# First version of a raw-Bass DLRM tower: gathers, pairwise dots by Gram matrices and a three-layer perceptron, batched in engine loops

A Trainium2 kernel in raw Bass, reviewed for correctness before it was run.

## The reference

~~~python
import numpy as np
import jax
import jax.numpy as jnp
def _softmax(x, axis=-1):
    return jax.nn.softmax(x, axis=axis)
def _gelu(x):
    return jax.nn.gelu(x, approximate=True)
def _silu(x):
    return jax.nn.silu(x)
def _sigmoid(x):
    return jax.nn.sigmoid(x)
def _layernorm(x, axis=-1, eps=1e-05):
    m = jnp.mean(x, axis=axis, keepdims=True)
    v = jnp.var(x, axis=axis, keepdims=True)
    return (x - m) / jnp.sqrt(v + eps)
def _scatter_add(tgt, idx, src, axis=0):
    return tgt.at[idx].add(src)
def _segment_sum(src, seg, n):
    return jax.ops.segment_sum(src, seg, n)
kernel_name = 'mk_dlrm_tower_d1_rec_r8_db30f1'
def setup_inputs(seed: int=0):
    np.random.seed(seed)
    _w = jnp.asarray
    def _rec_inputs():
        import jax
        import jax.numpy as jnp
        _tk = jax.random.key(seed)
        dense_ctx = jax.random.normal(jax.random.fold_in(_tk, 190), (512, 16), jnp.float32)
        ids = jnp.stack([jax.random.randint(jax.random.fold_in(_tk, 200 + f), (512,), 0, v, jnp.int32) for f, v in enumerate([1000, 1250, 1000, 1000, 1000, 1000, 1000, 12500, 1250, 1250, 1000, 12500, 1250, 1000, 1000, 1250, 1250, 1000, 1250, 1250, 1000, 12500, 1000, 1000, 1250, 1000, 1000, 12500, 1000, 1250, 1000, 1000])], axis=1)
        tbl_0 = 0.05 * jax.random.normal(jax.random.fold_in(_tk, 500 + 0), (1000, 256), jnp.float32)
        tbl_1 = 0.05 * jax.random.normal(jax.random.fold_in(_tk, 500 + 1), (1250, 256), jnp.float32)
        tbl_2 = 0.05 * jax.random.normal(jax.random.fold_in(_tk, 500 + 2), (1000, 256), jnp.float32)
        tbl_3 = 0.05 * jax.random.normal(jax.random.fold_in(_tk, 500 + 3), (1000, 256), jnp.float32)
        tbl_4 = 0.05 * jax.random.normal(jax.random.fold_in(_tk, 500 + 4), (1000, 256), jnp.float32)
        tbl_5 = 0.05 * jax.random.normal(jax.random.fold_in(_tk, 500 + 5), (1000, 256), jnp.float32)
        tbl_6 = 0.05 * jax.random.normal(jax.random.fold_in(_tk, 500 + 6), (1000, 256), jnp.float32)
        tbl_7 = 0.05 * jax.random.normal(jax.random.fold_in(_tk, 500 + 7), (12500, 256), jnp.float32)
        tbl_8 = 0.05 * jax.random.normal(jax.random.fold_in(_tk, 500 + 8), (1250, 256), jnp.float32)
        tbl_9 = 0.05 * jax.random.normal(jax.random.fold_in(_tk, 500 + 9), (1250, 256), jnp.float32)
        tbl_10 = 0.05 * jax.random.normal(jax.random.fold_in(_tk, 500 + 10), (1000, 256), jnp.float32)
        tbl_11 = 0.05 * jax.random.normal(jax.random.fold_in(_tk, 500 + 11), (12500, 256), jnp.float32)
        tbl_12 = 0.05 * jax.random.normal(jax.random.fold_in(_tk, 500 + 12), (1250, 256), jnp.float32)
        tbl_13 = 0.05 * jax.random.normal(jax.random.fold_in(_tk, 500 + 13), (1000, 256), jnp.float32)
        tbl_14 = 0.05 * jax.random.normal(jax.random.fold_in(_tk, 500 + 14), (1000, 256), jnp.float32)
        tbl_15 = 0.05 * jax.random.normal(jax.random.fold_in(_tk, 500 + 15), (1250, 256), jnp.float32)
        tbl_16 = 0.05 * jax.random.normal(jax.random.fold_in(_tk, 500 + 16), (1250, 256), jnp.float32)
        tbl_17 = 0.05 * jax.random.normal(jax.random.fold_in(_tk, 500 + 17), (1000, 256), jnp.float32)
        tbl_18 = 0.05 * jax.random.normal(jax.random.fold_in(_tk, 500 + 18), (1250, 256), jnp.float32)
        tbl_19 = 0.05 * jax.random.normal(jax.random.fold_in(_tk, 500 + 19), (1250, 256), jnp.float32)
        tbl_20 = 0.05 * jax.random.normal(jax.random.fold_in(_tk, 500 + 20), (1000, 256), jnp.float32)
        tbl_21 = 0.05 * jax.random.normal(jax.random.fold_in(_tk, 500 + 21), (12500, 256), jnp.float32)
        tbl_22 = 0.05 * jax.random.normal(jax.random.fold_in(_tk, 500 + 22), (1000, 256), jnp.float32)
        tbl_23 = 0.05 * jax.random.normal(jax.random.fold_in(_tk, 500 + 23), (1000, 256), jnp.float32)
        tbl_24 = 0.05 * jax.random.normal(jax.random.fold_in(_tk, 500 + 24), (1250, 256), jnp.float32)
        tbl_25 = 0.05 * jax.random.normal(jax.random.fold_in(_tk, 500 + 25), (1000, 256), jnp.float32)
        tbl_26 = 0.05 * jax.random.normal(jax.random.fold_in(_tk, 500 + 26), (1000, 256), jnp.float32)
        tbl_27 = 0.05 * jax.random.normal(jax.random.fold_in(_tk, 500 + 27), (12500, 256), jnp.float32)
        tbl_28 = 0.05 * jax.random.normal(jax.random.fold_in(_tk, 500 + 28), (1000, 256), jnp.float32)
        tbl_29 = 0.05 * jax.random.normal(jax.random.fold_in(_tk, 500 + 29), (1250, 256), jnp.float32)
        tbl_30 = 0.05 * jax.random.normal(jax.random.fold_in(_tk, 500 + 30), (1000, 256), jnp.float32)
        tbl_31 = 0.05 * jax.random.normal(jax.random.fold_in(_tk, 500 + 31), (1000, 256), jnp.float32)
        _rk = jax.random.fold_in(_tk, 7)
        W_top1 = 0.0441942 * jax.random.normal(jax.random.fold_in(_tk, 801), (512, 512), jnp.float32)
        W_top2 = 0.0441942 * jax.random.normal(jax.random.fold_in(_tk, 802), (512, 256), jnp.float32)
        W_top3 = 0.0625 * jax.random.normal(jax.random.fold_in(_tk, 803), (256, 1), jnp.float32)
        b_top1 = jnp.zeros((512,), jnp.float32)
        b_top2 = jnp.zeros((256,), jnp.float32)
        return (dense_ctx, ids, tbl_0, tbl_1, tbl_2, tbl_3, tbl_4, tbl_5, tbl_6, tbl_7, tbl_8, tbl_9, tbl_10, tbl_11, tbl_12, tbl_13, tbl_14, tbl_15, tbl_16, tbl_17, tbl_18, tbl_19, tbl_20, tbl_21, tbl_22, tbl_23, tbl_24, tbl_25, tbl_26, tbl_27, tbl_28, tbl_29, tbl_30, tbl_31, W_top1, b_top1, W_top2, b_top2, W_top3)
    dense_ctx, ids, tbl_0, tbl_1, tbl_2, tbl_3, tbl_4, tbl_5, tbl_6, tbl_7, tbl_8, tbl_9, tbl_10, tbl_11, tbl_12, tbl_13, tbl_14, tbl_15, tbl_16, tbl_17, tbl_18, tbl_19, tbl_20, tbl_21, tbl_22, tbl_23, tbl_24, tbl_25, tbl_26, tbl_27, tbl_28, tbl_29, tbl_30, tbl_31, W_top1, b_top1, W_top2, b_top2, W_top3 = _rec_inputs()
    def _L0_rec_setup():
        import jax, jax.numpy as jnp
        import numpy as np
        B, N, D = (1024, 32, 256)
        key = jax.random.key(seed)
        x = jax.random.normal(key, (B, N, D), dtype=jnp.float32)
        return {'x': x}
    _L0_rec_all = _L0_rec_setup()
    _L0_rec_in = {k: v for k, v in _L0_rec_all.items() if k in ()}
    del _L0_rec_all
    return {'dense_ctx': dense_ctx, 'ids': ids, 'tbl_0': tbl_0, 'tbl_1': tbl_1, 'tbl_2': tbl_2, 'tbl_3': tbl_3, 'tbl_4': tbl_4, 'tbl_5': tbl_5, 'tbl_6': tbl_6, 'tbl_7': tbl_7, 'tbl_8': tbl_8, 'tbl_9': tbl_9, 'tbl_10': tbl_10, 'tbl_11': tbl_11, 'tbl_12': tbl_12, 'tbl_13': tbl_13, 'tbl_14': tbl_14, 'tbl_15': tbl_15, 'tbl_16': tbl_16, 'tbl_17': tbl_17, 'tbl_18': tbl_18, 'tbl_19': tbl_19, 'tbl_20': tbl_20, 'tbl_21': tbl_21, 'tbl_22': tbl_22, 'tbl_23': tbl_23, 'tbl_24': tbl_24, 'tbl_25': tbl_25, 'tbl_26': tbl_26, 'tbl_27': tbl_27, 'tbl_28': tbl_28, 'tbl_29': tbl_29, 'tbl_30': tbl_30, 'tbl_31': tbl_31, 'W_top1': W_top1, 'b_top1': b_top1, 'W_top2': W_top2, 'b_top2': b_top2, 'W_top3': W_top3}
def reference(dense_ctx, ids, tbl_0, tbl_1, tbl_2, tbl_3, tbl_4, tbl_5, tbl_6, tbl_7, tbl_8, tbl_9, tbl_10, tbl_11, tbl_12, tbl_13, tbl_14, tbl_15, tbl_16, tbl_17, tbl_18, tbl_19, tbl_20, tbl_21, tbl_22, tbl_23, tbl_24, tbl_25, tbl_26, tbl_27, tbl_28, tbl_29, tbl_30, tbl_31, W_top1, b_top1, W_top2, b_top2, W_top3):
    import jax
    import jax.numpy as jnp
    def _L0_rec_ref(x):
        import jax, jax.numpy as jnp
        import numpy as np
        B, N, D = (1024, 32, 256)
        b, n, d = x.shape
        iu, ju = jnp.triu_indices(n, k=1)
        dots = jnp.einsum('bnd,bmd->bnm', x, x)
        return dots[:, iu, ju]
    e = jnp.stack([tbl_0[ids[:, 0]], tbl_1[ids[:, 1]], tbl_2[ids[:, 2]], tbl_3[ids[:, 3]], tbl_4[ids[:, 4]], tbl_5[ids[:, 5]], tbl_6[ids[:, 6]], tbl_7[ids[:, 7]], tbl_8[ids[:, 8]], tbl_9[ids[:, 9]], tbl_10[ids[:, 10]], tbl_11[ids[:, 11]], tbl_12[ids[:, 12]], tbl_13[ids[:, 13]], tbl_14[ids[:, 14]], tbl_15[ids[:, 15]], tbl_16[ids[:, 16]], tbl_17[ids[:, 17]], tbl_18[ids[:, 18]], tbl_19[ids[:, 19]], tbl_20[ids[:, 20]], tbl_21[ids[:, 21]], tbl_22[ids[:, 22]], tbl_23[ids[:, 23]], tbl_24[ids[:, 24]], tbl_25[ids[:, 25]], tbl_26[ids[:, 26]], tbl_27[ids[:, 27]], tbl_28[ids[:, 28]], tbl_29[ids[:, 29]], tbl_30[ids[:, 30]], tbl_31[ids[:, 31]]], axis=1)
    z = _L0_rec_ref(e)
    z = z.reshape(z.shape[0], -1)
    h = jnp.concatenate([z, dense_ctx], axis=1)
    h = jnp.maximum(h @ W_top1 + b_top1, 0.0)
    h = jnp.maximum(h @ W_top2 + b_top2, 0.0)
    y = h @ W_top3
    return y
_drawn_inputs = setup_inputs
def setup_inputs(seed=0):
    import zlib
    import numpy as np
    out = dict(_drawn_inputs(seed))
    spreads = {'b_top1': (0.0, 0.1), 'b_top2': (0.0, 0.1)}
    factors = {}
    for name, (base, spread) in spreads.items():
        noise = np.random.default_rng([zlib.crc32(name.encode()), seed]).standard_normal(out[name].shape)
        drawn = base * np.exp(spread * noise) if base else spread * noise
        out[name] = jnp.asarray(drawn.astype(out[name].dtype))
    for name, factor in factors.items():
        out[name] = (out[name] * factor).astype(out[name].dtype)
    return out
~~~

## The kernel

A first version; none has passed the check yet.

The kernel gathers 32 embeddings per sample from one concatenated table, four samples to a 128-partition tile. It transposes each tile on TensorE and forms all pairwise dots as a 128×128 Gram matrix. The four diagonal blocks are spread into `dots`, laid out so that a permuted, zero-padded `W_top1` turns the triangle selection into plain matmuls. Four of the five hand-synchronised engine programs loop over four batches of 128 samples, double-buffering transposes and Grams and computing each layer's ReLU tile as soon as its matmul group ends.

~~~python
import numpy as np
FIELDS = 32
DIM = 256
SAMPLES = 512
DENSE = 16
HIDDEN1 = 512
HIDDEN2 = 256
P = 128
SPG = P // FIELDS
BATCH = 128
BATCHES = SAMPLES // BATCH
GROUPS = BATCH // SPG
QUAD = 4
QUADS = GROUPS // QUAD
HALF = GROUPS // 2
CHUNKS = DIM // P
JO = FIELDS // SPG
M1 = HIDDEN1 // P
M2 = HIDDEN2 // P
def build_program(nc, tables, ids, limits, dense_t, w1_in, b1_in, w2_in, b2_in, w3_in, y_out):
    from contextlib import ExitStack
    import concourse.bass as bass
    import concourse.mybir as mybir
    fp32 = mybir.dt.float32
    int32 = mybir.dt.int32
    ALU = mybir.AluOpType
    ACT = mybir.ActivationFunctionType
    with ExitStack() as ctx:
        def sbuf(name, shape, dtype=fp32):
            return ctx.enter_context(nc.sbuf_tensor(name, shape, dtype))
        def psum(name, shape):
            return ctx.enter_context(nc.psum_tensor(name, shape, fp32))
        def sem(name):
            return ctx.enter_context(nc.semaphore(name))
        ids_sb = sbuf("ids_sb", [P, SAMPLES // SPG], int32)
        limits_sb = sbuf("limits_sb", [P, 2])
        rows = [sbuf(f"rows{h}", [P, HALF], int32) for h in range(2)]
        emb = sbuf("emb", [P, GROUPS, DIM])
        embT = sbuf("embT", [P, 2, CHUNKS, QUAD, P])
        dots = sbuf("dots", [P, JO, SAMPLES])
        ident = sbuf("ident", [P, P])
        w1 = sbuf("w1", [P, JO, HIDDEN1])
        w2 = sbuf("w2", [P, M1, HIDDEN2])
        w3 = sbuf("w3", [P, M2])
        b1 = sbuf("b1", [P, M1])
        b2 = sbuf("b2", [P, M2])
        h1T = sbuf("h1T", [P, M1, BATCH])
        h2T = sbuf("h2T", [P, M2, BATCH])
        y_sb = sbuf("y_sb", [1, SAMPLES])
        embT_ps = [[psum(f"embT_ps{r}{c}", [P, QUAD, P]) for c in range(CHUNKS)] for r in range(2)]
        gram_ps = [psum(f"gram_ps{r}", [P, QUAD, P]) for r in range(2)]
        h1_ps = psum("h1_ps", [P, M1, BATCH])
        h2_ps = psum("h2_ps", [P, M1, BATCH])
        ids_here = sem("ids_here")
        limits_here = sem("limits_here")
        dense_here = sem("dense_here")
        w1_here = sem("w1_here")
        w2_here = sem("w2_here")
        small_here = [sem(n) for n in ("w3_here", "b1_here", "b2_here")]
        pad_zeroed = sem("pad_zeroed")
        ident_zeroed = sem("ident_zeroed")
        ident_ready = sem("ident_ready")
        rows_ready = sem("rows_ready")
        emb_here = [sem(f"emb_here{n}") for n in range(QUADS)]
        transposed = sem("transposed")
        embT_dve = sem("embT_dve")
        embT_act = sem("embT_act")
        gram_done = sem("gram_done")
        dots_dve = sem("dots_dve")
        dots_act = sem("dots_act")
        h1_done = sem("h1_done")
        h1_ready = sem("h1_ready")
        h2_done = sem("h2_done")
        h2_ready = sem("h2_ready")
        y_done = sem("y_done")
        y_ready = sem("y_ready")
        stored = sem("stored")
        block = ctx.enter_context(nc.Block())
        ACT_S = (0,)
        DVE_S = (1, 2, 3)
        def spread(copy, k, n, s, q, *args):
            first = 1 if q == 0 else 0
            src = gram_ps[n % 2][FIELDS * s:FIELDS * (s + 1), :,
                                 FIELDS * s + JO * q + first:FIELDS * s + JO * (q + 1)]
            at = BATCH * k + GROUPS * s + QUAD * n
            dst = dots[FIELDS * q:FIELDS * (q + 1), first:JO, bass.ds(at, QUAD)]
            return copy(dst, src.rearrange("i g j -> i j g"), *args)
        @block.sync
        def _(sp):
            sp.dma_start(ids_sb[:, :], ids).then_inc(ids_here, 16)
            sp.dma_start(w1[:, :, :], w1_in).then_inc(w1_here, 16)
            sp.dma_start(w2[:, :, :], w2_in).then_inc(w2_here, 16)
            sp.wait_ge(pad_zeroed, 1)
            sp.dma_start(dots[0:DENSE, 0, :], dense_t).then_inc(dense_here, 16)
            sp.wait_ge(y_ready, BATCHES)
            sp.dma_start(y_out.rearrange("b a -> a b"), y_sb[:, :]).then_inc(stored, 16)
            sp.wait_ge(stored, 16)
        @block.gpsimd
        def _(pool):
            def gathers(k):
                for h in range(2):
                    pool.wait_ge(rows_ready, 2 * k + h + 1)
                    for g in range(HALF):
                        slot = h * HALF + g
                        pool.indirect_dma_start(
                            emb[:, slot, :], None, tables,
                            bass.IndirectOffsetOnAxis(rows[h][:, g:g + 1], 0),
                        ).then_inc(emb_here[slot // QUAD], 16)
            pool.wait_ge(ident_zeroed, 1)
            pool.affine_select(out=ident[:, :], in_=ident[:, :], compare_op=ALU.not_equal, fill=1.0,
                               base=0, pattern=[[-1, P]], channel_multiplier=1).then_inc(ident_ready, 1)
            with pool.Fori(0, BATCHES) as k:
                gathers(k)
        @block.scalar
        def _(act):
            act.dma_start(limits_sb[:, :], limits).then_inc(limits_here, 16)
            for s, dst, src in zip(small_here, (w3, b1, b2), (w3_in, b1_in, b2_in)):
                act.dma_start(dst[:, :], src).then_inc(s, 16)
            act.wait_ge(small_here[1], 16)
            act.wait_ge(small_here[2], 16)
            def take_embT(k, n):
                act.wait_ge(transposed, QUADS * k + n + 1)
                act.activation(embT[:, n % 2, 1, :, :], embT_ps[n % 2][1][:, :, :],
                               ACT.Copy).then_inc(embT_act, 1)
            def place_dots(k, n):
                act.wait_ge(gram_done, QUADS * k + n + 1)
                for s in ACT_S:
                    for q in range(SPG):
                        last = spread(act.activation, k, n, s, q, ACT.Copy)
                last.then_inc(dots_act, 1)
            def batch(k):
                take_embT(k, 0)
                for n in range(QUADS):
                    if n + 1 < QUADS:
                        take_embT(k, n + 1)
                    place_dots(k, n)
                for m in range(M1):
                    act.wait_ge(h1_done, M1 * k + m + 1)
                    act.activation(h1T[:, m, :], h1_ps[:, m, :], ACT.Relu,
                                   bias=b1[:, m:m + 1]).then_inc(h1_ready, 1)
                for m in range(M2):
                    act.wait_ge(h2_done, M2 * k + m + 1)
                    act.activation(h2T[:, m, :], h2_ps[:, m, :], ACT.Relu,
                                   bias=b2[:, m:m + 1]).then_inc(h2_ready, 1)
            with act.Fori(0, BATCHES) as k:
                batch(k)
        @block.vector
        def _(dve):
            dve.memset(ident[:, :], 0.0).then_inc(ident_zeroed, 1)
            dve.memset(dots[0:FIELDS, 0, :], 0.0).then_inc(pad_zeroed, 1)
            dve.wait_ge(ids_here, 16)
            dve.wait_ge(limits_here, 16)
            def stage_rows(k, h):
                dve.tensor_scalar(rows[h][:, :], ids_sb[:, bass.ds(GROUPS * k + HALF * h, HALF)],
                                  limits_sb[:, 0:1], limits_sb[:, 1:2],
                                  ALU.min, ALU.add).then_inc(rows_ready, 1)
            def take_embT(k, n):
                dve.wait_ge(transposed, QUADS * k + n + 1)
                dve.tensor_copy(embT[:, n % 2, 0, :, :], embT_ps[n % 2][0][:, :, :]).then_inc(embT_dve, 1)
            def place_dots(k, n):
                dve.wait_ge(gram_done, QUADS * k + n + 1)
                for s in DVE_S:
                    for q in range(SPG):
                        last = spread(dve.tensor_copy, k, n, s, q)
                last.then_inc(dots_dve, 1)
            def batch(k, more):
                take_embT(k, 0)
                for n in range(QUADS):
                    if n + 1 < QUADS:
                        take_embT(k, n + 1)
                    if more and n + 1 == HALF // QUAD:
                        stage_rows(k + 1, 0)
                    if more and n + 1 == QUADS - 1:
                        stage_rows(k + 1, 1)
                    place_dots(k, n)
                dve.wait_ge(y_done, k + 1)
                dve.tensor_copy(y_sb[0:1, bass.ds(BATCH * k, BATCH)], h2_ps[0:1, M2, :]).then_inc(y_ready, 1)
            stage_rows(0, 0)
            stage_rows(0, 1)
            with dve.Fori(0, BATCHES - 1) as k:
                batch(k, more=True)
            batch(BATCHES - 1, more=False)
        @block.tensor
        def _(pe):
            def transposes(k, n):
                pe.wait_ge(emb_here[n], 16 * QUAD * (k + 1))
                if n >= 2:
                    pe.wait_ge(embT_dve, QUADS * k + n - 1)
                    pe.wait_ge(embT_act, QUADS * k + n - 1)
                for c in range(CHUNKS):
                    for g in range(QUAD):
                        last = pe.transpose(embT_ps[n % 2][c][:, g, :],
                                            emb[:, QUAD * n + g, P * c:P * (c + 1)], ident[:, :])
                last.then_inc(transposed, 1)
            def gram(k, n):
                pe.wait_ge(embT_dve, QUADS * k + n + 1)
                pe.wait_ge(embT_act, QUADS * k + n + 1)
                if n >= 2:
                    pe.wait_ge(dots_dve, QUADS * k + n - 1)
                    pe.wait_ge(dots_act, QUADS * k + n - 1)
                for g in range(QUAD):
                    for c in range(CHUNKS):
                        e = embT[:, n % 2, c, g, :]
                        last = pe.matmul(gram_ps[n % 2][:, g, :], e, e,
                                         start=(c == 0), stop=(c == CHUNKS - 1))
                last.then_inc(gram_done, 1)
            def perceptron(k):
                pe.wait_ge(dots_dve, QUADS * (k + 1))
                pe.wait_ge(dots_act, QUADS * (k + 1))
                for m in range(M1):
                    for j in range(JO):
                        last = pe.matmul(h1_ps[:, m, :], w1[:, j, P * m:P * (m + 1)],
                                         dots[:, j, bass.ds(BATCH * k, BATCH)],
                                         start=(j == 0), stop=(j == JO - 1))
                    last.then_inc(h1_done, 1)
                pe.wait_ge(y_ready, k)
                for m in range(M2):
                    for c in range(M1):
                        if m == 0:
                            pe.wait_ge(h1_ready, M1 * k + c + 1)
                        last = pe.matmul(h2_ps[:, m, :], w2[:, c, P * m:P * (m + 1)], h1T[:, c, :],
                                         start=(c == 0), stop=(c == M1 - 1))
                    last.then_inc(h2_done, 1)
                for c in range(M2):
                    pe.wait_ge(h2_ready, M2 * k + c + 1)
                    last = pe.matmul(h2_ps[0:1, M2, :], w3[:, c:c + 1], h2T[:, c, :],
                                     start=(c == 0), stop=(c == M2 - 1))
                last.then_inc(y_done, 1)
            def batch(k):
                transposes(k, 0)
                for n in range(QUADS):
                    if n + 1 < QUADS:
                        transposes(k, n + 1)
                    gram(k, n)
                perceptron(k)
            pe.wait_ge(ident_ready, 1)
            pe.wait_ge(w1_here, 16)
            pe.wait_ge(w2_here, 16)
            pe.wait_ge(small_here[0], 16)
            pe.wait_ge(dense_here, 16)
            with pe.Fori(0, BATCHES) as k:
                batch(k)
def kernel(**inputs):
    import concourse.bacc as bacc
    from concourse import mybir
    from concourse.bass_utils import run_bass_kernel_spmd
    a = {name: np.asarray(value) for name, value in inputs.items()}
    tables = [a[f"tbl_{f}"] for f in range(FIELDS)]
    heights = np.array([t.shape[0] for t in tables])
    limits = np.stack([np.tile(heights - 1, SPG), np.tile(np.cumsum(heights) - heights, SPG)], axis=1)
    ids = a["ids"].reshape(BATCHES, SPG, GROUPS, FIELDS).transpose(1, 3, 0, 2).reshape(P, SAMPLES // SPG)
    w1 = np.zeros((SPG, FIELDS, JO, HIDDEN1), a["W_top1"].dtype)
    first, second = np.triu_indices(FIELDS, 1)
    w1[second // JO, first, second % JO] = a["W_top1"][:len(first)]
    w1[0, :DENSE, 0] = a["W_top1"][len(first):]
    def by_partition(x):
        return x.reshape(-1, P, x.shape[-1]).transpose(1, 0, 2)
    arrays = {
        "tables": np.concatenate(tables, axis=0),
        "ids": ids,
        "limits": limits.astype(np.float32),
        "dense_t": a["dense_ctx"].T,
        "w1": w1.reshape(P, JO, HIDDEN1),
        "b1": a["b_top1"].reshape(M1, P).T,
        "w2": by_partition(a["W_top2"]),
        "b2": a["b_top2"].reshape(M2, P).T,
        "w3": a["W_top3"].reshape(M2, P).T,
    }
    arrays = {name: np.ascontiguousarray(x) for name, x in arrays.items()}
    nc = bacc.Bacc("TRN2", target_bir_lowering=False, num_devices=1)
    t = {name: nc.dram_tensor(f"in_{name}", x.shape, mybir.dt.from_np(x.dtype), kind="ExternalInput").ap()
         for name, x in arrays.items()}
    y = nc.dram_tensor("y", (SAMPLES, 1), mybir.dt.float32, kind="ExternalOutput").ap()
    build_program(nc, t["tables"], t["ids"], t["limits"], t["dense_t"], t["w1"], t["b1"], t["w2"],
                  t["b2"], t["w3"], y)
    r = run_bass_kernel_spmd(nc, [{f"in_{name}": x for name, x in arrays.items()}], core_ids=[0])
    return r.results[0]["y"]
~~~

## The check

The check is the build for the chip, then a run in the instruction-level simulator with its race detector on. The run must end, and the outputs must be finite and agree with the reference within bounds. The ways it can end:

A. it passes
B. a data race: two accesses to the same memory (SBUF, PSUM or DRAM) that nothing orders, a PSUM bank conflict among them
C. a semaphore race: a wait that different increments can meet, or an increment or clear that is not ordered with a wait and can change what the wait sees
D. deadlock or hang: instructions wait on each other for ever, whether the build finds the cycle, the simulator stops, or the run times out
E. NaN or inf turns up in an output or on the way
F. wrong values: finite, but they differ from the reference by more than the check allows
G. a read of memory that was never written or still holds another tile's data, or an access out of bounds
H. the build refuses the kernel: no space, an operand or instruction that the hardware rules do not allow, or a check of the builder such as low-precision accumulation
I. the chip stops the program with an error

## The review, before the run

**PSUM budget.** `embT_ps` takes four banks, `gram_ps` two, `h1_ps` one and `h2_ps` one. Each tensor is 4×128 fp32, exactly 2 KiB, so all eight banks are in use and each tensor is one bank.

**embT_ps.** DVE reads the c=0 banks and ACT the c=1 banks, so they never meet. PE rewrites bank pair n%2 only after `pe.wait_ge(embT_dve, QUADS * k + n - 1)` and its `embT_act` twin. For n=0 and 1 of the next batch, `gram(k, 7)` has already waited for 8k+8. Safe.

**gram_ps.** PE reuses a bank after `dots_dve` and `dots_act` reach 8k+n-1, and `perceptron` waits for 8(k+1) before the next batch. ACT (s=0) and DVE (s=1,2,3) read one bank at the same time, but in different 32-partition quadrants. The Trainium skill's PSUM page allows that. Safe at bank × quadrant granularity.

**h1_ps.** PE runs eight matmuls into `h1_ps[:, m, :]`, increments `h1_done` and goes straight on to m+1. ACT wakes on `act.wait_ge(h1_done, M1 * k + m + 1)` and reads `h1_ps[:, m, :]`.

At `h1_done` = 4k+1, ACT reads columns 0–127 of the bank on all four quadrants while PE writes columns 128–255 of the same bank on the same quadrants. PE does not look at `h1_ready` until the h2 loop, so nothing orders the two. The bytes are disjoint, but the PSUM page says a TensorE write against a ScalarE read in one bank × quadrant collides even at disjoint columns.

The overlap is certain in time as well: the read takes a few hundred nanoseconds, and eight fp32 matmuls follow immediately.

**h2_ps.** The pattern repeats. ACT reads m=0 on `h2_done` = 2k+1 while PE writes m=1. The y matmul into `h2_ps[0:1, M2, :]` starts at `h2_ready` = 2k+1, while ACT may still read `h2_ps[:, 1, :]`, quadrant 0 included. Reuse across batches is ordered by `pe.wait_ge(y_ready, k)`.

**Accumulation bits.** Groups in a bank run one after another, so a later `start` clears only finished groups. The values would be right.

**emb and rows.** `stage_rows(k + 1, 0)` follows DVE's wait for `transposed` ≥ 8k+5, so slots 0–15 have been read and their gathers have landed. `stage_rows(k + 1, 1)` follows 8k+8. Safe.

**emb_here[n].** Four gathers of 16 make 64 per trip, and the wait is 64(k+1). The next trip's increments cannot start before that wait has passed.

**rows_ready.** There are 2+3·2 = 8 increments, and the last wait is for 8. Safe.

**embT in SBUF.** Slot n%2 is rewritten after the writer's own `gram_done` wait for quad n-2. Safe.

**h1T, h2T.** ACT rewrites them only after a later PE increment, so their readers are finished. Safe.

**dots.** Each batch has its own columns. Row j=0 of partitions 0–31 is zeroed, then partitions 0–15 take the dense features after `pad_zeroed`. `first = 1` keeps the spread off that row. Every element is initialised.

**Deadlock.** PE runs transposes(n+1) before gram(n), and DVE and ACT take n+1 before placing n. Each wait needs only earlier steps. No cycle was found.

**Layout.** Sample = 128k+32s+g matches both `ids` and `at`. `w1[second // JO, first, second % JO]` matches partition 32q+i, row j. Unused products meet zero weights and finite dots.

**Numerics.** All math is fp32. Row numbers reach at most 80,499, below 2^24.

**Build.** SBUF use is well under the limit. What remains is builder risk from loop-register expressions in waits and slices.

**Least trust:** the two perceptron banks, first `h1_ps[:, m + 1, :]` being written while ACT reads `h1_ps[:, m, :]`. Groups signal one at a time although all of them live in one bank.

Chances: A 12%, B 71%, C 2%, D 3%, E 1%, F 3%, G 2%, H 5%, I 1%.

Forecast: B.

## The result

The version failed with a data race.

~~~text
PsumBankConflict: PSUM bank conflict (core 0): Activation READ(h1_ps) and the earlier PE WRITE(h1_ps) both use PSUM bank 6, partitions 0-31, and nothing orders them: the earlier instruction is PE instruction #145 and engine Activation is only synchronized with PE instructions through #136. Two engines may not access one 2048-byte PSUM bank within the same 32-partition quadrant at the same time, reads included and whether or not their bytes overlap (here partitions 0-127 on PE and 0-127 on Activation): the bank is one single-ported RAM per partition and the hardware does not arbitrate. On trn2 the NEFF runs to completion and NRT reports TRAINIUM_NC_ERROR_TYPE_PSUM_COLLISION (NRT_EXEC_COMPLETED_WITH_ERR, code 1004), a colliding read can return corrupted data and a colliding Activation or DVE write is mostly dropped; measured for every pairing of a PE write, an Activation read or write and a DVE read or write in one block, clean across quadrants and across banks. Order the two with a semaphore wait, or put them on different banks. (neuron-cc's scheduler fences such pairs, in a pass concourse does not run; Tile serializes the accesses to each PSUM bank.)
Prior Instruction I-1641 :  PE Matmult out=[dt.float32@h1_ps_set+256:[[512, 128], [1, 128]]] in=[dt.float32@dots_set:R[PE_tmp_1581][[4096, 128], [1, 128]], dt.float32@w1_set+256:[[4096, 128], [1, 128]]] start_tensor_calc=True stop_tensor_calc=False tile_size=(128, 128) tile_position=(0, 0) 
Current Instruction I-463 : ACT Activation wait:S[h1_done]>=R[Activation_tmp_460] out=[dt.float32@h1T_set:[[512, 128], [1, 128]]] in=[dt.float32@h1_ps_set:[[512, 128], [1, 128]], dt.float32@b1_set:[[4, 128], [1, 1]], 1, 0] func=ActivationFunctionType.Relu  update:S[h1_ready]++1
~~~

## The repair

A later version passed the same check. Against the failing version:

~~~diff
--- before.py
+++ after.py
@@ -49,8 +49,10 @@
         y_sb = sbuf("y_sb", [1, SAMPLES])
         embT_ps = [[psum(f"embT_ps{r}{c}", [P, QUAD, P]) for c in range(CHUNKS)] for r in range(2)]
         gram_ps = [psum(f"gram_ps{r}", [P, QUAD, P]) for r in range(2)]
-        h1_ps = psum("h1_ps", [P, M1, BATCH])
-        h2_ps = psum("h2_ps", [P, M1, BATCH])
+        mlp_ps = [psum(f"mlp_ps{r}", [P, QUAD, P]) for r in range(2)]
+        h1_ps = [ps[:, 0, :] for ps in (*mlp_ps, *gram_ps)]
+        h2_ps = [ps[:, 0, :] for ps in mlp_ps]
+        y_ps = mlp_ps[0][0:1, 0, :]
         ids_here = sem("ids_here")
         limits_here = sem("limits_here")
         dense_here = sem("dense_here")
@@ -61,6 +63,7 @@
         ident_zeroed = sem("ident_zeroed")
         ident_ready = sem("ident_ready")
         rows_ready = sem("rows_ready")
+        half_begun = sem("half_begun")
         emb_here = [sem(f"emb_here{n}") for n in range(QUADS)]
         transposed = sem("transposed")
         embT_dve = sem("embT_dve")
@@ -100,6 +103,7 @@
             def gathers(k):
                 for h in range(2):
                     pool.wait_ge(rows_ready, 2 * k + h + 1)
+                    pool.sem_inc(half_begun, 1)
                     for g in range(HALF):
                         slot = h * HALF + g
                         pool.indirect_dma_start(
@@ -136,11 +140,11 @@
                     place_dots(k, n)
                 for m in range(M1):
                     act.wait_ge(h1_done, M1 * k + m + 1)
-                    act.activation(h1T[:, m, :], h1_ps[:, m, :], ACT.Relu,
+                    act.activation(h1T[:, m, :], h1_ps[m], ACT.Relu,
                                    bias=b1[:, m:m + 1]).then_inc(h1_ready, 1)
                 for m in range(M2):
                     act.wait_ge(h2_done, M2 * k + m + 1)
-                    act.activation(h2T[:, m, :], h2_ps[:, m, :], ACT.Relu,
+                    act.activation(h2T[:, m, :], h2_ps[m], ACT.Relu,
                                    bias=b2[:, m:m + 1]).then_inc(h2_ready, 1)
             with act.Fori(0, BATCHES) as k:
                 batch(k)
@@ -174,7 +178,7 @@
                         stage_rows(k + 1, 1)
                     place_dots(k, n)
                 dve.wait_ge(y_done, k + 1)
-                dve.tensor_copy(y_sb[0:1, bass.ds(BATCH * k, BATCH)], h2_ps[0:1, M2, :]).then_inc(y_ready, 1)
+                dve.tensor_copy(y_sb[0:1, bass.ds(BATCH * k, BATCH)], y_ps).then_inc(y_ready, 1)
             stage_rows(0, 0)
             stage_rows(0, 1)
             with dve.Fori(0, BATCHES - 1) as k:
@@ -207,23 +211,23 @@
             def perceptron(k):
                 pe.wait_ge(dots_dve, QUADS * (k + 1))
                 pe.wait_ge(dots_act, QUADS * (k + 1))
+                pe.wait_ge(y_ready, k)
                 for m in range(M1):
                     for j in range(JO):
-                        last = pe.matmul(h1_ps[:, m, :], w1[:, j, P * m:P * (m + 1)],
+                        last = pe.matmul(h1_ps[m], w1[:, j, P * m:P * (m + 1)],
                                          dots[:, j, bass.ds(BATCH * k, BATCH)],
                                          start=(j == 0), stop=(j == JO - 1))
                     last.then_inc(h1_done, 1)
-                pe.wait_ge(y_ready, k)
                 for m in range(M2):
                     for c in range(M1):
                         if m == 0:
                             pe.wait_ge(h1_ready, M1 * k + c + 1)
-                        last = pe.matmul(h2_ps[:, m, :], w2[:, c, P * m:P * (m + 1)], h1T[:, c, :],
+                        last = pe.matmul(h2_ps[m], w2[:, c, P * m:P * (m + 1)], h1T[:, c, :],
                                          start=(c == 0), stop=(c == M1 - 1))
                     last.then_inc(h2_done, 1)
                 for c in range(M2):
                     pe.wait_ge(h2_ready, M2 * k + c + 1)
-                    last = pe.matmul(h2_ps[0:1, M2, :], w3[:, c:c + 1], h2T[:, c, :],
+                    last = pe.matmul(y_ps, w3[:, c:c + 1], h2T[:, c, :],
                                      start=(c == 0), stop=(c == M2 - 1))
                 last.then_inc(y_done, 1)
             def batch(k):
~~~

## Which parts matter

Each of these was run through the same check:

- only the part of the repair at lines 64 to 103 (from `emb_here = [sem(f"emb_here{n}") for n in range(QUADS)]`) of the failing version: failed with a data race, as before
- only the part of the repair at lines 139 to 143 (from `act.activation(h1T[:, m, :], h1_ps[:, m, :], ACT.Relu,`) of the failing version: was refused by the build ("AssertionError: activation partition size mismatch: AP[0] has 128 partitions, AP[1] has 4 partitions /   line 274, in kernel: build_program(nc, t["tables"], t["ids"], t["limits"], t["dense_t"], t["w1"], t["b1"], t["w2"], /   line 114, in build_program: @block.scalar")
- only the part of the repair at lines 210 to 216 (from `for m in range(M1):`) of the failing version: was refused by the build ("AssertionError: matmul output partition dimension mismatch: expected 128 (lhsT free dimension), but got 4 /   line 183, in build_program: @block.tensor /   line 242, in _: batch(k)")
- the repair without its part at lines 64 to 103 (from `emb_here = [sem(f"emb_here{n}") for n in range(QUADS)]`) of the failing version: passed the check

## Why

**The lines.** `h1_ps = psum("h1_ps", [P, M1, BATCH])` holds 4×128 fp32 per partition. That is 2048 bytes, one whole PSUM bank, so all four column groups share it. PE fills group m with eight matmuls, runs `last.then_inc(h1_done, 1)` and goes straight on to group m+1. ACT runs `act.wait_ge(h1_done, M1 * k + m + 1)` and reads `h1_ps[:, m, :]`. PE first looks at `h1_ready` in the h2 loop, after all four groups. That leaves ACT's read of one group unordered with PE's writes of the later groups, in all four quadrants of one bank.

**The arithmetic.** In the first trip, before `perceptron`, PE issues 8×8 = 64 transposes and 8×8 = 64 Gram matmuls, 128 in all. Group 0 is then #129 to #136, group 1 is #137 to #144, and #145 opens group 2.

The message agrees. ACT is synchronized through #136, which carries the first `h1_done`. The conflicting #145 writes `h1_ps_set+256` with `start_tensor_calc=True`, which is m=2, j=0. ACT reads `h1_ps_set` at offset 0, which is m=0. The count assumes that waits are not numbered, and the offsets bear it out. Group 1's writes are equally unordered; the output does not say why #145 was the one named.

**The repair.** What removes the conflict is the new placement, with the edits that use it. `h1_ps = [ps[:, 0, :] for ps in (*mlp_ps, *gram_ps)]` gives each h1 group its own bank. `h2_ps` gets two banks and `y_ps` lies in the first of them. The total stays eight, because the h1 groups borrow the Gram banks once these are idle.

Each reuse is ordered:
- Before h1 enters `gram_ps`, `perceptron` waits for `dots_dve` and `dots_act` at 8(k+1).
- Before h2 m=0 overwrites `mlp_ps[0]`, PE waits for `h1_ready` 4k+1, so ACT has read h1 group 0. The later `h1_ready` waits cover `mlp_ps[1]` and the Gram banks.
- Before y overwrites `mlp_ps[0]`, PE waits for `h2_ready` 2k+1. ACT's other h2 read is in `mlp_ps[1]`, and the wait for `h2_ready` 2k+2 orders it before the next trip's h1 writes there.
- Before the next trip's h1 overwrites y, the moved `pe.wait_ge(y_ready, k)` orders DVE's read.

This is a cure: every pair of accesses by two engines to the perceptron's PSUM operands is now either on different banks or behind a wait.

**What the part runs decide.** `half_begun` has nothing to do with the fault. Alone it left the race, and the repair without it passed. The ACT edits alone and the h1 matmul edits alone were refused by the build. On the old three-dimensional tensor, `h1_ps[m]` is an operand of 4 partitions instead of 128. Those refusals show only that the edits depend on the new declarations.

**Not settled.** The old `h2_ps` had the same pattern: ACT may read m=0 while PE writes m=1, and the y matmul may start while ACT reads m=1. The run stopped before any report on it, so a repair of h1 alone is not run. Whether the moved `y_ready` wait is needed is not run either. `dots_dve` at 8(k+2), posted by DVE after its copy of y for trip k, appears to give the same order. Keeping one bank and making PE wait for `h1_ready` before each next group would also order the pair, at the price of overlap (not run).

## On a chip

It would do harm on a chip wherever the two accesses overlap in time: the program runs to its end with status 1004 and ACT's reads of `h1_ps` can return wrong data. This rests on the Trainium skill's page "PSUM — Partial Sum Buffer", which gives collisions at disjoint columns of one bank and quadrant, and on the tool message; no chip run is shown.

## The review in hindsight

The forecast was right, and the first place named is the one reported. The deciding step compared the granularity of the signal with that of the bank. PE posts `h1_done` per group, "PE does not look at `h1_ready` until the h2 loop", and all four groups lie in one 2 KiB bank. Counting the banks at the start made that visible.

One step claimed too much: "The overlap is certain in time as well". No timing was computed for the fp32 matmuls or for ACT's wake-up, and none was needed, since the check objects to a pair that nothing orders. The conflict was described as m against m+1, while the message names a write of group 2 against the read of group 0; the missing order is the same. The `h2_ps` suspicion follows from the same code but no run reported on it.

## What to carry to other kernels

When a producer signals each piece of a PSUM tensor so that a reader can start early, check which bank the next piece is written to. Disjoint columns are not enough: a PE write and an ACT or DVE access in one bank and 32-partition quadrant need to be moved to different banks or quadrants, or ordered by a wait on the completion of the earlier one. When pieces are then spread over borrowed banks, list for each bank every earlier access by another engine and the wait that covers it.
